# A change to a kernel

A Trainium2 kernel in raw Bass. Each change is traced through the code before it is run; then its result is given, and at the end why.

## The inputs

From the reference program:

~~~python
kernel_name = 'mk_adaln_ffn_d1_seqx_r2_412dc3'
~~~

The reference program's inputs, by name, type and shape:

~~~text
x: float32 [32, 128, 512]
itok_B_0_63: int32 [32]
L0_cond_W: float32 [64, 512, 512]
L0_cond_b: float32 [64, 512]
L0_ffn_w_gate: float32 [1536, 512]
L0_ffn_w_up: float32 [1536, 512]
L0_ffn_w_down: float32 [512, 1536]
~~~

## The kernel

This version passes the check below. Parts that the changes do not touch are left out, as marked.

~~~python
from contextlib import ExitStack
import concourse.bass as bass
from concourse import mybir
B, S, H = 32, 128, 512
CATS = 64
INNER = 1536
BLOCK = 32
P = 128
CHUNK = 512
CHUNKS = B * S // CHUNK
BPC = CHUNK // S
KH = H // P
NT = INNER // P
ROW = NT * CHUNK
PIECE_TILES = 3
PIECE = PIECE_TILES * CHUNK
Q = NT // PIECE_TILES
PIECES = Q * CHUNKS
WCOLS = INNER * H // P
WBLOCKS = WCOLS // BLOCK
TILE_BLOCKS = 512 // BLOCK
SLICES = 3
WSLICES = WCOLS // 512
BANKS = 6
PASS1 = (6, 5, 6, 5, 6, 6, 0, 0)
LEAD = 8
RING = 4
SPILLED = 19
KEPT = PIECES - SPILLED
AHEAD = 6
PASS2 = {5: (0, 0, 3, 4), 6: (4, 4, 4, 4), 7: (4, 4, 1, 0)}
MSLOTS = 4
ACT_MAG = 3
ACT_QMAX = 32767.0
W_QMAX = 7.0
TINY = 1e-12
ROUND = 1.5 * 2.0 ** 23
ROUND32 = ROUND * 32
RMAX = bass.bass_isa.ReduceOp.max
def adaln_ffn(nc, x, cats, cond_w, cond_b, w_gate, w_up, w_down, out):
    f32, f16, i16 = mybir.dt.float32, mybir.dt.float16, mybir.dt.int16
    i32, u16, bf16 = mybir.dt.int32, mybir.dt.uint16, mybir.dt.bfloat16
    ALU, ACT, AX = mybir.AluOpType, mybir.ActivationFunctionType, mybir.AxisListType
    gate_dram = nc.dram_tensor("gate_scratch", (PIECES, P, PIECE), f32, kind="Internal").ap()
    up_dram = nc.dram_tensor("up_scratch", (PIECES, P, PIECE), f32, kind="Internal").ap()
    prod_dram = nc.dram_tensor("product_scratch", (SPILLED, P, PIECE), f32, kind="Internal").ap()
    ctx = ExitStack()
    with ctx:
        arena = ctx.enter_context(nc.sbuf_tensor("arena", [P, 207 * 1024], mybir.dt.uint8))
        base = nc.sbuf_base - 207 * 1024
        def place(name, offset, shape, dt):
            return nc.alloc_sbuf_tensor_at(name, [P] + shape, dt, offset=base + offset)
        K = 1024
        wt_gate = place("wt_gate", 0, [2, KH, INNER], f16)
# ... lines 55 to 65 left out
        act_codes = place("act_codes", 0, [PIECES, PIECE], i16)
        wt_up = place("wt_up", 96 * K, [2, KH, INNER], f16)
        wt_down = place("wt_down", 120 * K, [2, NT, H], f16)
        w_ring = place("w_ring", 96 * K, [BPC, KH, H], f32)
        x_ring = place("x_ring", 128 * K, [BPC, H], f32)
        xt = place("xt", 136 * K, [2, KH, S], f32)
        R = 144 * K
        wf = place("wf", R, [WSLICES, 512], f32)
        ws = place("ws", R + 24 * K, [SLICES, 512], f32)
        wparts = place("wparts", R + 30 * K, [SLICES, 2, 512], f16)
        stage = place("stage", R + 36 * K, [2, PIECE_TILES, CHUNK], f32)
        gate_ring = place("gate_ring", R, [RING, PIECE], f32)
# ... lines 78 to 93 left out
        C = R + 56 * K
        wstep = place("wstep", C, [3, WBLOCKS], f32)
        wrecip = place("wrecip", C + 2304, [3, WBLOCKS], f32)
        ident32 = place("ident32", C + 4608, [P], f32)
        ident16 = place("ident16", C + 5120, [P], f16)
        bias = place("bias", C + 5376, [B, KH], f32)
        cat_f = place("cat_f", C + 5888, [B], f32)
# ... lines 101 to 107 left out
        NS = 48
# ... lines 109 to 111 left out
        def cond_chunk_at(i):
            last = isinstance(i, int) and i == CHUNKS - 1
            return cond_last[:, 0:1, :, :] if last else cond_head[:, bass.ds(i, 1), :, :]
        def xq_at(i, part):
            last = isinstance(i, int) and i == CHUNKS - 1
            return xq_last[:, 0:1, part, :, :] if last else xq_head[:, bass.ds(i, 1), part, :, :]
        def act_piece(n):
            return act_codes[:, bass.ds(n, 1), :].rearrange("p a n -> p (a n)")
        def gate_piece(j):
            return (j + LEAD) % PIECES
        def product_at(j):
            if j >= PIECES - RING:
                return gate_ring[:, j % RING, :]
            return prod_ring[:, j % RING, :] if j < SPILLED + RING else prod_kept[:, j - SPILLED - RING, :]
        def back_slot(k):
            return (k + RING) % AHEAD
        def up_slot(p):
            return (p + AHEAD - 1) % AHEAD
        def max_piece(k):
            return (k - 2) % PIECES if k < 2 else k if k < PIECES - 2 else k - PIECES + 2
        def up_again(q):
            return up_ring[:, up_slot(PIECES - 4 + q % 2), :]
        def gate_again(q):
            return (gate_odd if q % 2 else gate_even)[:, :]
        def o_slot(h, q):
            if h == 0:
                return o_even[:, q, :, :, :]
            return o_odd_head[:, q, :, :, :] if q < Q // 2 else o_odd_tail[:, q - Q // 2, :, :, :]
        def stored(n, side):
            return 16 * (PIECES // 2 * side + Q // 2 * (n // Q) + n % Q // 2 + 1)
        def mag_by_act(j):
            return j % ACT_MAG == 0
        def mags_to(j):
            return sum(mag_by_act(i) == mag_by_act(j) for i in range(j + 1))
        def due(count, at, of):
            return -(-(at + 1) * count // of) + -at * count // of
        names = iter(range(NS))
        def scalar_column():
            n = next(names)
            return scal[:, n:n + 1]
        psum = [ctx.enter_context(nc.psum_tensor(f"bank{n}", [P, CHUNK], f32)) for n in range(6)]
        wt_bank = ctx.enter_context(nc.psum_tensor("wt_bank", [P, 2, KH, P], f16))
        bias_bank = ctx.enter_context(nc.psum_tensor("bias_bank", [P, 512], f32))
        def down_bank(h, r):
            if h == 0:
                return psum[r][:, :]
            if r < 2:
                return psum[BPC + r][:, :]
            if r == 2:
                return wt_bank[:, :, :, :].rearrange("p h k n -> p (h k n)").bitcast(f32)
            return bias_bank[:, :]
        def sem(name):
            return ctx.enter_context(nc.semaphore(name))
        idx_in, bias_in, wgate_in, wup_in = sem("idx_in"), sem("bias_in"), sem("wgate_in"), sem("wup_in")
        w_in = [sem(f"w_in{n}") for n in range(BPC)]
        x_in = [sem(f"x_in{n}") for n in range(BPC)]
        consts, idents = sem("consts"), sem("idents")
        onehot_made, bias_summed, bias_ready = sem("onehot_made"), sem("bias_summed"), sem("bias_ready")
        x_turned, x_copied = sem("x_turned"), sem("x_copied")
        cond_done, cond_copied = sem("cond_done"), sem("cond_copied")
        w_scaled, w_rounded, w_stepped = sem("w_scaled"), sem("w_rounded"), sem("w_stepped")
        w_high, w_low, w_turned, wt_ready = sem("w_high"), sem("w_low"), sem("w_turned"), sem("wt_ready")
        wscale_ready = sem("wscale_ready")
        wblocks_maxed = sem("wblocks_maxed")
        wdown_tile_in, wdown_maxed = sem("wdown_tile_in"), sem("wdown_maxed")
        wdown_in = [sem(f"wdown_in{m}") for m in range(KH)]
        xcode_made, xhigh_made, xq_ready = sem("xcode_made"), sem("xhigh_made"), sem("xq_ready")
        tile_done, tile_copied, piece_maxed = sem("tile_done"), sem("tile_copied"), sem("piece_maxed")
        part_maxed = sem("part_maxed")
        stage_out = [sem(f"stage_out{n}") for n in range(2)]
        gate_in = [sem(f"gate_in{n}") for n in range(RING)]
        code_made, sig_made, sigq_made = sem("code_made"), sem("sig_made"), sem("sigq_made")
        neg_made, mag_vector, mag_scalar = sem("neg_made"), sem("mag_vector"), sem("mag_scalar")
        product_made = sem("product_made")
        product_out = [sem(f"product_out{n}") for n in range(RING)]
        back_in = [sem(f"back_in{n}") for n in range(AHEAD)]
        act_made = sem("act_made")
        up_in = [sem(f"up_in{n}") for n in range(AHEAD)]
        umag_made, max_used = sem("umag_made"), sem("max_used")
        up_again_in = [sem(f"up_again_in{n}") for n in range(2)]
# ... lines 192 to 212 left out
        R_X, R_GATE, R_ACT, R_UP, R_PROD = 1, 2, 3, 4, 5
# ... lines 214 to 218 left out
        def piece_rows(dram, n):
            return dram[bass.ds(n, 1), :, :].rearrange("a p n -> (a p) n")
        def held(eng, value):
            if not isinstance(value, int):
                eng.compute_val(value)
            return value
        block = ctx.enter_context(nc.Block())
        @block.sync
        def _(sp):
            def load_x_batch(i, r, first):
                b = BPC * i + r
                if not first:
                    turned = held(sp, b - BPC + 1)
                    sp.wait_ge(idx_in, 16)
                    sp.wait_ge(x_turned, turned)
                sp.dma_start(x_ring[:, r, :],
                             x_flat[bass.ds(b, 1), :, :].rearrange("a s d -> (a s) d")).then_inc(x_in[r], 16)
            def load_w_batch(i, r, first):
                b = BPC * i + r
                cat = sp.value_load(cat_id[0:1, bass.ds(b, 1)], min_val=0, max_val=CATS - 1)
                sp.wait_ge(idx_in, 16)
                if not first:
                    sp.wait_ge(cond_done, b - BPC + 1)
                sp.dma_start(w_ring[:, r, :, :],
                             cond_w[bass.ds(cat, 1), :, :].rearrange("a (k p) h -> p (a k) h", p=P))\
                    .then_inc(w_in[r], 16)
            sp.dma_start(cat_id[0:1, :], cats.rearrange("(a n) -> a n", a=1)).then_inc(idx_in, 16)
            load_x_batch(0, 0, True)
            sp.wait_ge(idx_in, 16)
            for r in range(BPC):
                load_w_batch(0, r, True)
                if r < BPC - 1:
                    load_x_batch(0, r + 1, True)
            def load_chunk(i, gate_part):
                for r in range(BPC):
                    load_x_batch(i, r, False)
                    load_w_batch(i, r, False)
                    if gate_part is not None and r % 2 == 1:
                        at = SLICES * (gate_part + r // 2)
                        sp.dma_start(wf[:, at:at + SLICES, :], wg_view[:, at:at + SLICES, :]).then_inc(wgate_in, 16)
            load_chunk(1, 0)
            load_chunk(2, 2)
            with sp.Fori(3, CHUNKS) as i:
                load_chunk(i, None)
            sp.wait_ge(w_stepped, WSLICES)
            sp.dma_start(wf[:, :, :], wu_view).then_inc(wup_in, 16)
            with sp.Fori(0, KH) as m:
                sp.wait_ge(idx_in, 16)
                sp.wait_ge(wdown_maxed, m + 1)
                sp.dma_start(wd_tile[:, :], wd_view[:, bass.ds(m, 1), :].rearrange("p a i -> p (a i)"))\
                    .then_inc(wdown_tile_in, 16)
            sp.wait_ge(w_stepped, 2 * WSLICES)
            for m in range(KH):
                sp.dma_start(wf_down[:, m, :], wd_view[:, m, :]).then_inc(wdown_in[m], 16)
            def load_gate(j):
                n = gate_piece(j)
                sp.wait_ge(stage_out[n % Q % 2], stored(n, 0))
                sp.dma_start(gate_ring[:, j % RING, :], piece_rows(gate_dram, n)).then_inc(gate_in[j % RING], 16)
            def store_product(j):
                sp.wait_ge(product_made, j + 1)
                sp.dma_start(piece_rows(prod_dram, j), prod_ring[:, j % RING, :]).then_inc(product_out[j % RING], 16)
            sp.wait_ge(w_scaled, 3 * WSLICES)
            for j in range(RING):
                load_gate(j)
# ... lines 283 to 302 left out
            def load_gate_again(n, q):
                sp.dma_start(gate_again(q), piece_rows(gate_dram, n)).then_inc(gate_again_in[q % 2], 16)
            def load_again(n, q):
                sp.dma_start(up_again(q), piece_rows(up_dram, n)).then_inc(up_again_in[q % 2], 16)
                load_gate_again(n, q)
            def load_x(b, r):
                sp.dma_start(x_res[:, r % 2, :], x_flat[bass.ds(b, 1), :, :].rearrange("a s d -> (a s) d"))\
                    .then_inc(xres_in[r % 2], 16)
            for n in range(2):
# ... lines 312 to 321 left out
            for n in range(Q + 1, 2 * Q + 1):
                sp.wait_ge(ucode_made, n + 1)
                sp.wait_ge(sgn_made, n + 1)
                load_again(n + 2, n)
            def finish_chunk(i, pairs_left, last):
                for r in range(BPC):
                    if r < pairs_left:
# ... lines 329 to 335 left out
                    sp.wait_ge(y_made, made)
                    sp.dma_start(out[bass.ds(BPC * i + r, 1), :, :].rearrange("a s h -> (a s) h"),
                                 y_out[:, r % 2, :]).then_inc(y_out_done[r % 2], 16)
                    if not last or r < 2:
                        load_x(BPC * i + r + 2, r)
            with sp.Fori(0, CHUNKS - 3) as i:
                finish_chunk(i, BPC, False)
            finish_chunk(CHUNKS - 3, 1, False)
            finish_chunk(CHUNKS - 2, 0, False)
            finish_chunk(CHUNKS - 1, 0, True)
            for r in range(2):
                sp.wait_ge(y_out_done[r], 16 * B // 2)
        @block.gpsimd
        def _(pool):
            nc.gpsimd.iota(part_i[:, :], pattern=[[0, 1]], base=0, channel_multiplier=1).then_inc(consts, 1)
            nc.gpsimd.memset(ident32[:, :], 0.0).then_inc(idents, 1)
            nc.gpsimd.memset(ident16[:, :], 0.0).then_inc(idents, 1)
            pool.wait_ge(idents, 2)
            for ident in (ident32, ident16):
                nc.gpsimd.affine_select(out=ident[:, :], in_=ident[:, :], compare_op=ALU.not_equal, fill=1.0,
                                        base=0, pattern=[[-1, P]], channel_multiplier=1).then_inc(idents, 1)
            def over_partitions(which):
                pool.wait_ge(part_max, which + 1)
                nc.gpsimd.partition_all_reduce(am[which], pm[which], P, RMAX).then_inc(all_max, 1)
            for which in range(PROD + 1):
                over_partitions(which)
        @block.scalar
        def _(act):
            act.dma_start(cat_row[0:CATS, :], cats.rearrange("(a n) -> a n", a=1).to_broadcast([CATS, B]))\
                .then_inc(bias_in, 16)
            act.dma_start(bias_rows[0:CATS, :], cond_b).then_inc(bias_in, 16)
            def copy_xt(i, r, first):
                b = BPC * i + r
                act.wait_ge(x_turned, b + 1)
                if not first or r >= 2:
                    act.wait_ge(cond_done, b - 1)
                nc.scalar.activation(xt[:, r % 2, :, :], psum[4 + r % 2][:, :].rearrange("p (k s) -> p k s", k=KH),
                                     ACT.Copy).then_inc(x_copied, 1)
            def high_part(w, it, j, first):
                n = WSLICES * w + SLICES * it + j
                act.wait_ge(w_stepped, n + 1)
                if not first:
                    act.wait_ge(w_turned, n - SLICES + 1)
                nc.scalar.activation(wparts[:, j, 0, :], ws[:, j, :], ACT.Copy, scale=w_mul[w])\
                    .then_inc(w_high, 1)
            def copy_wt(w, it, j):
                n = WSLICES * w + SLICES * it + j
                act.wait_ge(w_turned, n + 1)
                if w < 2:
                    dst = (wt_gate, wt_up)[w][:, :, :, bass.ds((SLICES * it + j) * P, P)]
                else:
                    dst = wt_down[:, :, 4 * j:4 * j + 4, bass.ds(it * P, P)]
                nc.scalar.activation(dst, wt_bank[:, :, :, :], ACT.Copy).then_inc(wt_ready, 1)
            def cond_chunk(i, first, weights, first_slice=False):
                for r in range(BPC):
                    copy_xt(i, r, first)
                    if weights and r == 0 and not first_slice:
                        copy_wt(0, i - 5, SLICES - 1)
                    if weights and r >= 1:
                        high_part(0, i - 4, r - 1, first_slice)
                    if weights and r >= 2:
                        copy_wt(0, i - 4, r - 2)
            cond_chunk(0, True, False)
            with act.Fori(1, 4) as i:
                cond_chunk(i, False, False)
            act.wait_ge(wscale_ready, 1)
            cond_chunk(4, False, True, True)
            with act.Fori(5, CHUNKS) as i:
                cond_chunk(i, False, True)
            copy_wt(0, KH - 1, SLICES - 1)
            def copy_tile(i, n, first, dram, side):
                q, t = n // PIECE_TILES, NT * i + n
                done = 16 * (Q // 2) * i + 16 * (q // 2)
                if n % PIECE_TILES == 0 and (not first or q >= 2):
                    act.wait_ge(stage_out[q % 2], done)
                    act.wait_ge(piece_maxed, Q * i + q - 1)
                act.wait_ge(tile_done, t + 1)
                nc.scalar.activation(stage[:, q % 2, n % PIECE_TILES, :], psum[n % BANKS][:, :], ACT.Copy)\
                    .then_inc(tile_copied, 1)
                if n % PIECE_TILES == PIECE_TILES - 1:
                    act.wait_ge(tile_copied, t + 1)
                    act.dma_start(piece_rows(dram, Q * i + q - side * PIECES),
                                  stage[:, q % 2, :, :].rearrange("p t c -> p (t c)")).then_inc(stage_out[q % 2], 16)
            def gate_chunk(i, first, w, late):
                it = i if w == 1 else i - 4
                for n in range(NT):
                    copy_tile(i, n, first, gate_dram, 0)
                    if late:
                        if n == 7:
                            act.wait_ge(wscale_ready, w + 1)
                        if 7 <= n < 7 + SLICES:
                            high_part(w, it, n - 7, False)
                        if n >= NT - SLICES:
                            copy_wt(w, it, n - NT + SLICES)
                    else:
                        if n % 4 == 1:
                            high_part(w, it, n // 4, False)
                        if n % 4 == 3:
                            copy_wt(w, it, n // 4)
            gate_chunk(0, True, 1, True)
            with act.Fori(1, 4) as i:
                gate_chunk(i, False, 1, False)
            gate_chunk(4, False, 2, True)
            with act.Fori(5, CHUNKS) as i:
                gate_chunk(i, False, 2, False)
            def gate_code(j):
                act.wait_ge(scale_ready, R_GATE)
                act.wait_ge(gate_in[j % RING], 16 * (j // RING) + 16)
                if j >= 2:
                    act.wait_ge(sig_made, j - 1)
                    act.wait_ge(mag_scalar if mag_by_act(j - 2) else mag_vector, mags_to(j - 2))
                nc.scalar.activation(code[:, j % 2, :], gate_ring[:, j % RING, :], ACT.Copy, scale=k_g)\
                    .then_inc(code_made, 1)
            def sigmoid(j):
                act.wait_ge(code_made, j + 1)
                if j >= 2:
                    act.wait_ge(sigq_made, j - 1)
                nc.scalar.activation(sig[:, j % 2, :], code[:, j % 2, :], ACT.Sigmoid, scale=s_g)\
                    .then_inc(sig_made, 1)
            def code_magnitude(j):
                act.wait_ge(code_made, j + 1)
                if j >= 2:
                    act.wait_ge(product_made, j - 1)
                nc.scalar.activation(cmag[:, j % 2, :], code[:, j % 2, :], ACT.Abs).then_inc(mag_scalar, 1)
            j = 0
            for c in range(CHUNKS):
                for n in range(NT):
                    copy_tile(CHUNKS + c, n, False, up_dram, 1)
                    if j < PIECES and due(PASS1[c], n, NT):
                        if j == 0:
                            gate_code(0)
                        if j + 1 < PIECES:
                            gate_code(j + 1)
                        sigmoid(j)
                        if mag_by_act(j):
                            code_magnitude(j)
                        j += 1
            assert j == PIECES
            def up_magnitude(k):
                if k < 2:
                    src = stage[:, k, :, :].rearrange("p t c -> p (t c)")
                else:
                    act.wait_ge(up_in[up_slot(k - 2)], 16 * ((k - 2) // AHEAD) + 16)
                    src = up_ring[:, up_slot(k - 2), :]
                if k >= MSLOTS:
                    act.wait_ge(max_used, k - MSLOTS + 1)
                nc.scalar.activation(umag[:, k % MSLOTS, :], src, ACT.Abs, scale=k_u).then_inc(umag_made, 1)
            act.wait_ge(scale_ready, R_UP)
            for k in range(PIECES):
                up_magnitude(k)
            def up_codes(i, first):
                for q in range(Q):
                    act.wait_ge(gate_again_in[q % 2], 32 * i + (16 if q < 2 else 32))
                    if not first or q >= 2:
                        act.wait_ge(signed_made, Q * i + q - 1)
                    nc.scalar.activation(sgn[:, q % 2, :], gate_again(q), ACT.Sign).then_inc(sgn_made, 1)
                    if not first or q >= 2:
                        act.wait_ge(up_again_in[q % 2], 32 * i + (0 if q < 2 else 16))
                    if not first or q >= 2:
                        act.wait_ge(o_ready, Q * i + q - 1)
                    nc.scalar.activation(ocode[:, q % 2, :], up_again(q), ACT.Copy, scale=k_u)\
                        .then_inc(ucode_made, 1)
            act.wait_ge(umag_made, PIECES)
            up_codes(0, True)
            with act.Fori(1, CHUNKS) as i:
                up_codes(i, False)
        @block.tensor
        def _(pe):
            pe.wait_ge(idents, 4)
            def turn_x(i, r, first):
                b = BPC * i + r
                pe.wait_ge(x_in[r], 16 * i + 16)
                if not first or r >= 2:
                    pe.wait_ge(x_copied, b - 1)
                for k in range(KH):
                    mm = nc.tensor.transpose(psum[4 + r % 2][:, k * S:(k + 1) * S],
                                             x_ring[:, r, k * P:(k + 1) * P], ident32[:, :])
                mm.then_inc(x_turned, 1)
            def cond_matmul(i, r, first):
                b = BPC * i + r
                pe.wait_ge(x_copied, b + 1)
                pe.wait_ge(w_in[r], 16 * i + 16)
                if not first:
                    pe.wait_ge(cond_copied, b - BPC + 1)
                for m in range(KH):
                    for k in range(KH):
                        mm = nc.tensor.matmul(psum[r][:, m * S:(m + 1) * S], w_ring[:, r, k, m * P:(m + 1) * P],
                                              xt[:, r % 2, k, :], start=(k == 0), stop=(k == KH - 1))
                mm.then_inc(cond_done, 1)
            def turn_w(w, it, j, first):
                n = WSLICES * w + SLICES * it + j
                pe.wait_ge(w_low, n + 1)
                if not first:
                    pe.wait_ge(wt_ready, n)
                for h in range(2):
                    for k in range(4):
                        mm = nc.tensor.transpose(wt_bank[:, h, k, :], wparts[:, j, h, k * P:(k + 1) * P], ident16[:, :])
                mm.then_inc(w_turned, 1)
            def cond_chunk(i, first, last, weights):
                for r in range(BPC):
                    if r < BPC - 1:
                        turn_x(i, r + 1, first)
                    elif not last:
                        turn_x(i + 1, 0, False)
                    cond_matmul(i, r, first)
                    if weights and r >= 1:
                        turn_w(0, i - 4, r - 1, isinstance(i, int) and i == 4 and r == 1)
            turn_x(0, 0, True)
            pe.wait_ge(onehot_made, 1)
            for m in range(KH):
                mm = nc.tensor.matmul(bias_bank[:, m * B:(m + 1) * B], bias_rows[0:CATS, m * P:(m + 1) * P],
                                      onehot[0:CATS, :], start=True, stop=True)
            mm.then_inc(bias_summed, 1)
            cond_chunk(0, True, False, False)
            with pe.Fori(1, 4) as i:
                cond_chunk(i, False, False, False)
            cond_chunk(4, False, False, True)
            with pe.Fori(5, CHUNKS - 1) as i:
                cond_chunk(i, False, False, True)
            cond_chunk(CHUNKS - 1, False, True, True)
            def tile_matmul(i, c, n, wt, first):
                t = NT * i + n
                if not first or n >= BANKS:
                    pe.wait_ge(tile_copied, t - BANKS + 1)
                bank = psum[n % BANKS]
                for k in range(KH):
                    if first and n == 0:
                        pe.wait_ge(xq_ready, k + 1)
                    w_hi, w_lo = (wt[:, h, k, n * P:(n + 1) * P] for h in range(2))
                    x_hi, x_lo = (xq_at(c, h)[:, :, k, :].rearrange("p a s -> p (a s)") for h in range(2))
                    nc.tensor.matmul(bank[:, :], w_hi, x_hi, start=(k == 0), stop=False)
                    nc.tensor.matmul(bank[:, :], w_hi, x_lo, start=False, stop=False)
                    mm = nc.tensor.matmul(bank[:, :], w_lo, x_hi, start=False, stop=(k == KH - 1))
                mm.then_inc(tile_done, 1)
            def gate_chunk(i, w, late):
                it = i if w == 1 else i - 4
                first = isinstance(i, int) and i == 0
                if not first:
                    pe.wait_ge(xq_ready, KH + i)
                for n in range(NT):
                    tile_matmul(i, i, n, wt_gate, first)
                    if late and n >= NT - SLICES:
                        turn_w(w, it, n - NT + SLICES, False)
                    if not late and n % 4 == 3:
                        turn_w(w, it, n // 4, False)
            pe.wait_ge(wt_ready, WSLICES)
            gate_chunk(0, 1, True)
            with pe.Fori(1, 4) as i:
                gate_chunk(i, 1, False)
            gate_chunk(4, 2, True)
            with pe.Fori(5, CHUNKS - 1) as i:
                gate_chunk(i, 2, False)
            gate_chunk(CHUNKS - 1, 2, False)
            with pe.Fori(0, CHUNKS - 1) as i:
                for n in range(NT):
                    tile_matmul(CHUNKS + i, i, n, wt_up, False)
            for n in range(NT):
                tile_matmul(2 * CHUNKS - 1, CHUNKS - 1, n, wt_up, False)
            def down_tile(h, q, r, t):
                k, bank = PIECE_TILES * q + t, down_bank(h, r)
                o_hi, o_lo = (o_slot(h, q)[:, part, t, r * P:(r + 1) * P] for part in range(2))
                nc.tensor.matmul(bank, o_hi, wt_down[:, 0, k, :], start=(k == 0), stop=False)
                nc.tensor.matmul(bank, o_hi, wt_down[:, 1, k, :], start=False, stop=False)
                return nc.tensor.matmul(bank, o_lo, wt_down[:, 0, k, :], start=False, stop=(k == NT - 1))
            def first_piece():
                for t in range(PIECE_TILES):
                    if t < PIECE_TILES - 1:
                        pe.wait_ge(third_ready, t + 1)
                    else:
                        pe.wait_ge(o_ready, 1)
                    for r in range(BPC):
                        mm = down_tile(0, 0, r, t)
                mm.then_inc(piece_used, 1)
            def down_quarter(i, h, q, first):
                pe.wait_ge(o_ready, Q * i + q + 1)
                for r in range(BPC):
                    if q == 0 and not first:
                        pe.wait_ge(y_made, BPC * (i - 2) + r + 1)
                    for t in range(PIECE_TILES):
                        mm = down_tile(h, q, r, t)
                    if q == Q - 1:
                        mm.then_inc(out_done, 1)
                if q < Q - 1:
                    mm.then_inc(piece_used, 1)
            pe.wait_ge(tile_copied, 2 * NT * CHUNKS)
            for h in range(2):
                for q in range(Q):
                    if h == 0 and q == 0:
                        first_piece()
                    else:
                        down_quarter(h, h, q, True)
            with pe.Fori(1, CHUNKS // 2) as pair:
                for h in range(2):
                    for q in range(Q):
                        down_quarter(2 * pair + h, h, q, False)
        @block.vector
        def _(dve):
            steps = [0]
            def link(ins):
                steps[0] += 1
                ins.then_inc(scalar_step, 1)
                dve.wait_ge(scalar_step, steps[0])
            V = nc.vector
# ... lines 639 to 644 left out
            def weight_steps(w, which):
                link(V.tensor_scalar(wstep[:, w, :], wstep[:, w, :], 1.0 / W_QMAX, TINY, ALU.mult, ALU.max))
                link(V.reciprocal(wrecip[:, w, :], wstep[:, w, :]))
                V.tensor_reduce(pm[which], wstep[:, w, :], AX.X, ALU.max).then_inc(part_max, 1)
            def weight_scale(w, which):
                dve.wait_ge(all_max, which + 1)
                mul_i, div_i, e_i = (a.bitcast(i32) for a in (w_mul[w], w_div[w], tmp[1]))
                link(V.tensor_scalar(tmp[0], am[which], W_QMAX, None, ALU.mult))
                link(V.tensor_scalar(e_i, tmp[0].bitcast(i32), 23, None, ALU.logical_shift_right))
                link(V.tensor_scalar(tmp[2].bitcast(i32), e_i, -1.0, 268.0, ALU.mult, ALU.add))
                link(V.tensor_scalar(mul_i, tmp[2].bitcast(i32), 23, None, ALU.logical_shift_left))
                link(V.tensor_scalar(tmp[2].bitcast(i32), e_i, 14.0, None, ALU.subtract))
                steps[0] += 1
                V.tensor_scalar(div_i, tmp[2].bitcast(i32), 23, None, ALU.logical_shift_left).then_inc(scalar_step, 1)
                dve.wait_ge(scalar_step, steps[0])
                V.tensor_copy(tmp[0], am[which]).then_inc(wscale_ready, 1)
            def blocks(a, w, it, j):
                at = (SLICES * it + j) * TILE_BLOCKS
                return a[:, w, bass.ds(at, TILE_BLOCKS)].unsqueeze(2).to_broadcast([P, TILE_BLOCKS, BLOCK])
            def quantise_slice(w, it, j):
                n = WSLICES * w + SLICES * it + j
                src = wf[:, bass.ds(SLICES * it + j, 1), :].rearrange("p a (g e) -> p (a g) e", e=BLOCK)
                dst = ws[:, j, :].rearrange("p (g e) -> p g e", e=BLOCK)
                V.tensor_tensor(dst, src, blocks(wrecip, w, it, j), ALU.mult).then_inc(w_scaled, 1)
                dve.wait_ge(w_scaled, n + 1)
                V.tensor_scalar(ws[:, j, :], ws[:, j, :], ROUND, ROUND, ALU.add, ALU.subtract).then_inc(w_rounded, 1)
                dve.wait_ge(w_rounded, n + 1)
                V.tensor_tensor(dst, dst, blocks(wstep, w, it, j), ALU.mult).then_inc(w_stepped, 1)
            def low_part(w, it, j):
                n = WSLICES * w + SLICES * it + j
                dve.wait_ge(w_high, n + 1)
                V.scalar_tensor_tensor(out=wparts[:, j, 1, :], in0=ws[:, j, :], scalar=w_mul[w], in1=wparts[:, j, 0, :],
                                       op0=ALU.mult, op1=ALU.subtract).then_inc(w_low, 1)
            def add_bias(i, r):
                b = BPC * i + r
                dve.wait_ge(cond_done, b + 1)
                V.tensor_tensor(cond_chunk_at(i)[:, :, :, r * S:(r + 1) * S].rearrange("p a k s -> p (a k) s"),
                                psum[r][:, :].rearrange("p (k s) -> p k s", k=KH),
                                bias[:, bass.ds(b, 1), :].rearrange("p a k -> p (a k)").unsqueeze(2).to_broadcast([P, KH, S]),
                                ALU.add).then_inc(cond_copied, 1)
            def cond_chunk(i, weights, between=None):
                for r in range(BPC):
                    if weights and r < SLICES:
                        quantise_slice(0, i - 4, r)
                    if weights and r >= 1:
                        low_part(0, i - 4, r - 1)
                    add_bias(i, r)
                    if between:
                        between(r)
                dve.wait_ge(cond_copied, BPC * i + BPC)
                V.tensor_reduce(cond_max[:, bass.ds(i, 1)],
                                cond_chunk_at(i).rearrange("p a k s -> p (a k s)"),
                                AX.X, ALU.max, apply_absolute_value=True)
            dve.wait_ge(bias_summed, 1)
            link(V.tensor_copy(bias[:, :, :], bias_bank[:, 0:KH * B].rearrange("p (k b) -> p b k", k=KH)))
            cond_chunk(0, False)
            def gate_blocks(m):
                dve.wait_ge(wgate_in, 16 * m + 16)
                part = WBLOCKS // KH
                V.tensor_reduce(wstep[:, 0, m * part:(m + 1) * part],
                                wf[:, SLICES * m:SLICES * (m + 1), :].rearrange("p n (g e) -> p (n g) e", e=BLOCK),
                                AX.X, ALU.max, apply_absolute_value=True).then_inc(wblocks_maxed, 1)
            def after_chunk_3(r):
                if r == 0:
                    gate_blocks(3)
                if r == 1:
                    dve.wait_ge(wblocks_maxed, KH)
                    weight_steps(0, WG)
                if r == 3:
                    weight_scale(0, WG)
            cond_chunk(1, False, lambda r: gate_blocks(0) if r == 3 else None)
            cond_chunk(2, False, lambda r: gate_blocks(r // 2 + 1) if r % 2 == 1 else None)
            cond_chunk(3, False, after_chunk_3)
            with dve.Fori(4, CHUNKS - 1) as i:
                cond_chunk(i, True)
            def last_max(r):
                if r >= BPC - 2:
                    dve.wait_ge(cond_copied, B - BPC + r + 1)
                    old = (BPC - 1) * S
                    cols = slice(0, old) if r == BPC - 2 else slice(old, CHUNK)
                    at = CHUNKS - 1 if r == BPC - 2 else CHUNKS
                    link(V.tensor_reduce(cond_max[:, at:at + 1], cond_last[:, 0, :, cols], AX.XY, ALU.max,
                                         apply_absolute_value=True))
            for r in range(BPC):
                if r < SLICES:
                    quantise_slice(0, CHUNKS - 5, r)
                if r >= 1:
# ... lines 732 to 738 left out
            def split_codes(i, k=None):
                ks = slice(0, KH) if k is None else slice(k, k + 1)
                code = xcode[:, ks.start * CHUNK:ks.stop * CHUNK]
                count = KH + i if k is None else k + 1
                high, low = (xq_at(i, h)[:, :, ks, :].rearrange("p a k s -> p (a k s)") for h in range(2))
                V.tensor_scalar(high, code, ROUND32, ROUND32, ALU.add, ALU.subtract).then_inc(xhigh_made, 1)
                dve.wait_ge(xhigh_made, count)
                V.tensor_tensor(low, code, high, ALU.subtract).then_inc(xq_ready, 1)
                dve.wait_ge(xq_ready, count)
            def x_codes(i):
                whole = cond_chunk_at(i).rearrange("p a k s -> p (a k s)")
                V.tensor_scalar(xcode[:, :], whole, k_x, None, ALU.mult).then_inc(xcode_made, 1)
                dve.wait_ge(xcode_made, i + 1)
                split_codes(i)
            def piece_max(i, q, side):
                dve.wait_ge(tile_copied, NT * (CHUNKS * side + i) + PIECE_TILES * (q + 1))
                V.tensor_reduce(tile_max[:, side, bass.ds(Q * i + q, 1)], stage[:, q % 2, :, :].rearrange("p t c -> p (t c)"),
                                AX.X, ALU.max, apply_absolute_value=True).then_inc(piece_maxed, 1)
            def last_piece_max(side):
                for n, (a, b) in enumerate(((0, PIECE_TILES - 1), (PIECE_TILES - 1, PIECE_TILES))):
                    dve.wait_ge(tile_copied, NT * CHUNKS * (side + 1) - PIECE_TILES + b)
                    V.tensor_reduce(tile_max[:, side, PIECES - 1 + n:PIECES + n],
                                    stage[:, 1, a:b, :].rearrange("p t c -> p (t c)"),
                                    AX.X, ALU.max, apply_absolute_value=True)\
                        .then_inc(piece_maxed if n else part_maxed, 1)
            def down_blocks(i):
                dve.wait_ge(wdown_tile_in, 16 * i + 16)
                V.tensor_reduce(wstep[:, 2, bass.ds(i * (WBLOCKS // KH), WBLOCKS // KH)],
                                wd_tile[:, :].rearrange("p (g e) -> p g e", e=BLOCK),
                                AX.X, ALU.max, apply_absolute_value=True).then_inc(wdown_maxed, 1)
            def gate_chunk(i, w):
                it = i if w == 1 else i - 4
                last = isinstance(i, int) and i == CHUNKS - 1
                if not last:
                    x_codes(i + 1)
                for q in range(Q):
                    if q < SLICES:
                        quantise_slice(w, it, q)
                        low_part(w, it, q)
                    if last and q == Q - 1:
                        last_piece_max(0)
                    else:
                        piece_max(i, q, 0)
                if w == 1:
                    down_blocks(i)
# ... lines 784 to 822 left out
            def step_from_max(which, values, unit, step, factor, meanwhile=None):
                V.tensor_reduce(pm[which], values, AX.X, ALU.max).then_inc(part_max, 1)
                if meanwhile:
                    meanwhile()
                dve.wait_ge(all_max, which + 1)
                link(V.tensor_scalar(tmp[0], am[which], unit, 1.0 / ACT_QMAX, ALU.mult, ALU.mult))
                link(V.tensor_scalar(step, tmp[0], TINY, None, ALU.max))
                link(V.reciprocal(tmp[1], step))
                V.tensor_scalar(factor, tmp[1], unit, None, ALU.mult).then_inc(scale_ready, 1)
# ... lines 832 to 839 left out
            def code_magnitude(j):
                dve.wait_ge(code_made, j + 1)
                if j >= 2:
                    dve.wait_ge(product_made, j - 1)
                V.tensor_scalar(cmag[:, j % 2, :], code[:, j % 2, :], -1.0, None, ALU.mult).then_inc(neg_made, 1)
                dve.wait_ge(neg_made, mags_to(j))
                V.tensor_tensor(cmag[:, j % 2, :], code[:, j % 2, :], cmag[:, j % 2, :], ALU.max).then_inc(mag_vector, 1)
            def max_step(j):
# ... lines 848 to 858 left out
                if SPILLED + RING <= j < PIECES - RING:
                    at = j - SPILLED - RING
                    dve.wait_ge(tile_done, NT * (CHUNKS + -(-(6 * at + 6) // 8)))
                V.tensor_tensor_reduce(product_at(j), cmag[:, j % 2, :], sigq[:, :], 1.0, 0.0, ALU.mult, ALU.max,
                                       p_max[:, j:j + 1]).then_inc(product_made, 1)
            def act_step(m):
                n = gate_piece((SPILLED + m) % PIECES)
                used = -(-(3 * (n + 1) - 24) // 8)
                if used > 0 and 3 * n < 80:
                    dve.wait_ge(tile_done, NT * (CHUNKS + min(used, CHUNKS - 1)))
                if m >= RING:
                    dve.wait_ge(act_made, m - 2)
# ... lines 871 to 907 left out
            def product_max(k):
                dve.wait_ge(umag_made, k + 1)
                if k >= 2:
                    dve.wait_ge(max_used, k - 1)
                V.tensor_tensor_reduce(junk[:, k % 2, :], act_piece(max_piece(k)), umag[:, k % MSLOTS, :], 1.0, 0.0,
                                       ALU.mult, ALU.max, o_max[:, k:k + 1]).then_inc(max_used, 1)
# ... lines 914 to 917 left out
            def signed_up(i, q):
                dve.wait_ge(ucode_made, Q * i + q + 1)
                dve.wait_ge(sgn_made, Q * i + q + 1)
                V.tensor_tensor(ocode[:, q % 2, :], ocode[:, q % 2, :], sgn[:, q % 2, :], ALU.mult).then_inc(signed_made, 1)
            step_from_max(PROD, o_max[:, :], c_o, s_o, k_o, lambda: signed_up(0, 0))
            dve.wait_ge(scale_ready, R_PROD)
            def first_codes():
                dve.wait_ge(signed_made, 1)
                for t in range(PIECE_TILES):
                    cols, last = slice(t * CHUNK, (t + 1) * CHUNK), t == PIECE_TILES - 1
                    high, low = (o_slot(0, 0)[:, part, t, :] for part in range(2))
                    V.scalar_tensor_tensor(out=ocode[:, 0, cols], in0=act_codes[:, 0, cols], scalar=k_o,
                                           in1=ocode[:, 0, cols], op0=ALU.mult, op1=ALU.mult)\
                        .then_inc(prod_used if last else third_coded, 1)
                    dve.wait_ge(prod_used if last else third_coded, 1 if last else t + 1)
                    V.tensor_scalar(high, ocode[:, 0, cols], ROUND32, ROUND32, ALU.add, ALU.subtract)\
                        .then_inc(ohigh_made if last else third_high, 1)
                    dve.wait_ge(ohigh_made if last else third_high, 1 if last else t + 1)
                    V.tensor_tensor(low, ocode[:, 0, cols], high, ALU.subtract)\
                        .then_inc(o_ready if last else third_ready, 1)
                signed_up(0, 1)
                V.tensor_scalar(k_y, s_o, w_div[2], None, ALU.mult).then_inc(ky_made, 1)
            def product_codes(i, q, h, first, last=False):
                n = Q * i + q
                high, low = (o_slot(h, q)[:, part, :, :].rearrange("p t c -> p (t c)") for part in range(2))
# ... lines 943 to 956 left out
            def finish_tile(i, r, h, first):
                dve.wait_ge(out_done, BPC * i + r + 1)
                dve.wait_ge(xres_in[r % 2], 32 * i + (16 if r < 2 else 32))
                if not first or r >= 2:
                    dve.wait_ge(y_out_done[r % 2], 32 * i + (0 if r < 2 else 16))
                V.scalar_tensor_tensor(out=y_out[:, r % 2, :], in0=down_bank(h, r), scalar=k_y, in1=x_res[:, r % 2, :],
                                       op0=ALU.mult, op1=ALU.add).then_inc(y_made, 1)
# ... lines 964 to 969 left out
            dve.wait_ge(ky_made, 1)
            def down_pair(pair, first, last):
                for h in range(2):
                    i = 2 * pair + h
                    for q in range(Q):
                        product_codes(i, q, h, False, last and h == 1)
                        finish_tile(i - 2, q, h, first and h == 0)
# ... lines 977 to 983 left out
_INS = ['x', 'itok_B_0_63', 'L0_cond_W', 'L0_cond_b', 'L0_ffn_w_gate', 'L0_ffn_w_up', 'L0_ffn_w_down']
_OUTS = [((B, S, H), 'float32')]
def kernel(**inputs):
# ... lines 987 to 992 left out
    for name in _INS:
        a = _np.ascontiguousarray(inputs[name])
        arrays[f"in_{name}_dram"] = a
        args.append(nc.dram_tensor(f"in_{name}_dram", a.shape, _mybir.dt.from_np(a.dtype), kind="ExternalInput").ap())
    for i, (shape, dtype) in enumerate(_OUTS):
        dt = _mybir.dt.from_np(_np.dtype(dtype))
        args.append(nc.dram_tensor(f"out_{i}_dram", shape, dt, kind="ExternalOutput").ap())
# ... lines 1000 to 1004 left out
~~~

## The check

Each version is built for the chip and then run in the instruction-level simulator with its race detector on. The run must end, and the outputs must be finite and agree with the reference within bounds. A version can fail by a data race, a semaphore race, a deadlock, NaN or inf, wrong values, a read of memory that it has not written, or a refusal by the build. The simulator fills memory that was never written with NaN and refuses most reads of bytes that still belong to an earlier tile.

## Change 1, to the kernel above

~~~diff
--- before.py
+++ after.py
@@ -170,7 +170,7 @@
         x_turned, x_copied = sem("x_turned"), sem("x_copied")
         cond_done, cond_copied = sem("cond_done"), sem("cond_copied")
         w_scaled, w_rounded, w_stepped = sem("w_scaled"), sem("w_rounded"), sem("w_stepped")
-        w_high, w_low, w_turned, wt_ready = sem("w_high"), sem("w_low"), sem("w_turned"), sem("wt_ready")
+        w_high, w_low, wt_ready = sem("w_high"), sem("w_low"), sem("wt_ready")
         wscale_ready = sem("wscale_ready")
         wblocks_maxed = sem("wblocks_maxed")
         wdown_tile_in, wdown_maxed = sem("wdown_tile_in"), sem("wdown_maxed")
@@ -375,26 +375,27 @@
                 n = WSLICES * w + SLICES * it + j
                 act.wait_ge(w_stepped, n + 1)
                 if not first:
-                    act.wait_ge(w_turned, n - SLICES + 1)
+                    act.wait_ge(wt_ready, 32 * (n - SLICES + 1))
                 nc.scalar.activation(wparts[:, j, 0, :], ws[:, j, :], ACT.Copy, scale=w_mul[w])\
                     .then_inc(w_high, 1)
-            def copy_wt(w, it, j):
+            def turn_wt(w, it, j):
                 n = WSLICES * w + SLICES * it + j
-                act.wait_ge(w_turned, n + 1)
-                if w < 2:
-                    dst = (wt_gate, wt_up)[w][:, :, :, bass.ds((SLICES * it + j) * P, P)]
-                else:
-                    dst = wt_down[:, :, 4 * j:4 * j + 4, bass.ds(it * P, P)]
-                nc.scalar.activation(dst, wt_bank[:, :, :, :], ACT.Copy).then_inc(wt_ready, 1)
+                act.wait_ge(w_low, n + 1)
+                for h in range(2):
+                    if w < 2:
+                        dst = (wt_gate, wt_up)[w][:, h, :, bass.ds((SLICES * it + j) * P, P)]
+                    else:
+                        dst = wt_down[:, h, 4 * j:4 * j + 4, bass.ds(it * P, P)]
+                    act.dma_start(dst, wparts[:, j, h, :], transpose=True).then_inc(wt_ready, 16)
             def cond_chunk(i, first, weights, first_slice=False):
                 for r in range(BPC):
                     copy_xt(i, r, first)
                     if weights and r == 0 and not first_slice:
-                        copy_wt(0, i - 5, SLICES - 1)
+                        turn_wt(0, i - 5, SLICES - 1)
                     if weights and r >= 1:
                         high_part(0, i - 4, r - 1, first_slice)
                     if weights and r >= 2:
-                        copy_wt(0, i - 4, r - 2)
+                        turn_wt(0, i - 4, r - 2)
             cond_chunk(0, True, False)
             with act.Fori(1, 4) as i:
                 cond_chunk(i, False, False)
@@ -402,7 +403,7 @@
             cond_chunk(4, False, True, True)
             with act.Fori(5, CHUNKS) as i:
                 cond_chunk(i, False, True)
-            copy_wt(0, KH - 1, SLICES - 1)
+            turn_wt(0, KH - 1, SLICES - 1)
             def copy_tile(i, n, first, dram, side):
                 q, t = n // PIECE_TILES, NT * i + n
                 done = 16 * (Q // 2) * i + 16 * (q // 2)
@@ -426,12 +427,12 @@
                         if 7 <= n < 7 + SLICES:
                             high_part(w, it, n - 7, False)
                         if n >= NT - SLICES:
-                            copy_wt(w, it, n - NT + SLICES)
+                            turn_wt(w, it, n - NT + SLICES)
                     else:
                         if n % 4 == 1:
                             high_part(w, it, n // 4, False)
                         if n % 4 == 3:
-                            copy_wt(w, it, n // 4)
+                            turn_wt(w, it, n // 4)
             gate_chunk(0, True, 1, True)
             with act.Fori(1, 4) as i:
                 gate_chunk(i, False, 1, False)
@@ -522,37 +523,23 @@
                         mm = nc.tensor.matmul(psum[r][:, m * S:(m + 1) * S], w_ring[:, r, k, m * P:(m + 1) * P],
                                               xt[:, r % 2, k, :], start=(k == 0), stop=(k == KH - 1))
                 mm.then_inc(cond_done, 1)
-            def turn_w(w, it, j, first):
-                n = WSLICES * w + SLICES * it + j
-                pe.wait_ge(w_low, n + 1)
-                if not first:
-                    pe.wait_ge(wt_ready, n)
-                for h in range(2):
-                    for k in range(4):
-                        mm = nc.tensor.transpose(wt_bank[:, h, k, :], wparts[:, j, h, k * P:(k + 1) * P], ident16[:, :])
-                mm.then_inc(w_turned, 1)
-            def cond_chunk(i, first, last, weights):
+            def cond_chunk(i, first, last):
                 for r in range(BPC):
                     if r < BPC - 1:
                         turn_x(i, r + 1, first)
                     elif not last:
                         turn_x(i + 1, 0, False)
                     cond_matmul(i, r, first)
-                    if weights and r >= 1:
-                        turn_w(0, i - 4, r - 1, isinstance(i, int) and i == 4 and r == 1)
             turn_x(0, 0, True)
             pe.wait_ge(onehot_made, 1)
             for m in range(KH):
                 mm = nc.tensor.matmul(bias_bank[:, m * B:(m + 1) * B], bias_rows[0:CATS, m * P:(m + 1) * P],
                                       onehot[0:CATS, :], start=True, stop=True)
             mm.then_inc(bias_summed, 1)
-            cond_chunk(0, True, False, False)
-            with pe.Fori(1, 4) as i:
-                cond_chunk(i, False, False, False)
-            cond_chunk(4, False, False, True)
-            with pe.Fori(5, CHUNKS - 1) as i:
-                cond_chunk(i, False, False, True)
-            cond_chunk(CHUNKS - 1, False, True, True)
+            cond_chunk(0, True, False)
+            with pe.Fori(1, CHUNKS - 1) as i:
+                cond_chunk(i, False, False)
+            cond_chunk(CHUNKS - 1, False, True)
             def tile_matmul(i, c, n, wt, first):
                 t = NT * i + n
                 if not first or n >= BANKS:
@@ -567,25 +554,18 @@
                     nc.tensor.matmul(bank[:, :], w_hi, x_lo, start=False, stop=False)
                     mm = nc.tensor.matmul(bank[:, :], w_lo, x_hi, start=False, stop=(k == KH - 1))
                 mm.then_inc(tile_done, 1)
-            def gate_chunk(i, w, late):
-                it = i if w == 1 else i - 4
+            def gate_chunk(i):
                 first = isinstance(i, int) and i == 0
                 if not first:
                     pe.wait_ge(xq_ready, KH + i)
                 for n in range(NT):
                     tile_matmul(i, i, n, wt_gate, first)
-                    if late and n >= NT - SLICES:
-                        turn_w(w, it, n - NT + SLICES, False)
-                    if not late and n % 4 == 3:
-                        turn_w(w, it, n // 4, False)
-            pe.wait_ge(wt_ready, WSLICES)
-            gate_chunk(0, 1, True)
-            with pe.Fori(1, 4) as i:
-                gate_chunk(i, 1, False)
-            gate_chunk(4, 2, True)
-            with pe.Fori(5, CHUNKS - 1) as i:
-                gate_chunk(i, 2, False)
-            gate_chunk(CHUNKS - 1, 2, False)
+            pe.wait_ge(wt_ready, 32 * WSLICES)
+            gate_chunk(0)
+            with pe.Fori(1, CHUNKS - 1) as i:
+                gate_chunk(i)
+            gate_chunk(CHUNKS - 1)
+            pe.wait_ge(wt_ready, 64 * WSLICES)
             with pe.Fori(0, CHUNKS - 1) as i:
                 for n in range(NT):
                     tile_matmul(CHUNKS + i, i, n, wt_up, False)
@@ -617,6 +597,7 @@
                         mm.then_inc(out_done, 1)
                 if q < Q - 1:
                     mm.then_inc(piece_used, 1)
+            pe.wait_ge(wt_ready, 96 * WSLICES)
             pe.wait_ge(tile_copied, 2 * NT * CHUNKS)
             for h in range(2):
                 for q in range(Q):
~~~

### Trace

1. The diff, in order.
 - The semaphore `w_turned` disappears.
 - `high_part` now waits `wt_ready >= 32 * (n - SLICES + 1)`.
 - `copy_wt`, an ACT copy out of `wt_bank`, becomes `turn_wt`: two ACT-queue transposing DMAs from `wparts[:, j, h, :]` into `wt_gate`, `wt_up` or `wt_down`, each `.then_inc(wt_ready, 16)`.
 - The callers in `cond_chunk` and `gate_chunk` are renamed.
 - On PE, `turn_w` goes with its waits on `w_low` and `wt_ready`, and the chunk loops are merged.
 - PE waits become `32 * WSLICES`, a new `64 * WSLICES` before the up tiles, and a new `96 * WSLICES` before the down tiles.

2. Counts. `WCOLS = 1536 * 512 / 128 = 6144`, so `WSLICES = 12`; three weights give slices n = 0..35. Each slice adds 32, so the full totals are 384, 768 and 1152. These agree with the three PE waits.

3. Is the transposing DMA legal? The source is f16, two bytes, on 128 partitions; the destination is SBUF and the issuer is ACT. The Trainium skill's DMA page asks for HWDGE, a 2-byte type, a partition count that is a multiple of 16 and 32-byte alignment. Offsets inside `wparts` are multiples of 1024 bytes and destination column offsets are multiples of 256 bytes. The shapes are `[128, 512]` in and `[128, 4, 128]` out. The intended map is out[p, k, s] = in[s, 128k + p], as the eight PE transposes gave. The Trainium skill does not say whether this folded output is taken. That remains a risk, not a finding. Only ACT issues transposes, so there is no second transposing stream.

4. Do the DMAs read written bytes? For slice n, ACT writes part 0 and increments `w_high`; DVE's `low_part` waits `w_high, n + 1`, writes part 1 and increments `w_low`; `turn_wt` waits `w_low, n + 1`. Both halves are complete before either DMA is issued. Closed.

5. Can the destinations be overwritten while PE still reads old data? `wt_up` at 96K..120K and `wt_down` at 120K..144K cover `w_ring`, `x_ring` and `xt`. The first write to `wt_up` comes after ACT's `copy_tile(0, 9, ...)`, which waits `tile_done >= 10`. PE issues that tile after all `cond_matmul`s, and the tensor page gives matmuls program-order completion. The removed `w_turned` order is replaced here by `tile_done`.

6. Deadlock? In `gate_chunk(0, True, 1, True)`, `high_part` runs at n = 7, 8, 9 for slices 12, 13, 14 and waits 320, 352, 384. Slices 0..11 have all been issued by then, through `turn_wt(0, KH - 1, SLICES - 1)`. `turn_wt` waits on `w_low`, which the old PE turn also needed before `w_turned` could rise. The DVE side of this chunk is in `late_chunk`, left out and unchanged. The changed waits add no dependence on PE, so no new cycle arises.

7. Is the shared count `wt_ready` sound? For i = 5, `high_part(0, 1, 0)` has n = 3 and waits for 32. Slices 0, 1 and 2 have all been issued, six DMAs. Engine completions of slices 1 and 2 can help fill 32 on silicon, since the DMA page says completion is not FIFO per issuing engine and two DMAs in flight should not share a semaphore. Against that, the passing `wgate_in` is also shared by several sync-queue DMAs: part 1 is issued with no wait on part 0, and DVE waits 16 for part 0. The check therefore appears to take increments of one queue as ordered, although hardware would not promise it. This is a possible semaphore fault, weaker as the first report.

8. Who waits for the last reads of `wparts`? Formerly `copy_wt(2, 3, 2)` waited `w_turned >= 36` on ACT, so PE had finished reading `wparts` before ACT left the gate phase. Now the last `high_part`, n = 35, waits 32 * 33 = 1056, covering slices 0..32 at most. Slices 33, 34 and 35 are issued in `gate_chunk` i = 7 at n = 3, 7, 11. The only wait for all 1152 is PE's `96 * WSLICES`, after every up tile has been issued. It orders nothing on ACT or DVE during the first pass.

9. Could another wait cover them? At n = 11, `copy_tile` issues the store of q = 3 to `stage_out[1]`, and only then does `turn_wt(2, 3, 2)` issue slice 35. The next ACT work is `copy_tile(8, 0)`, waiting `stage_out[0]` for the store of q = 2. Then `due(6, 0, 12)` is 1, so `gate_code(0)` and `gate_code(1)` follow at once, waiting `scale_ready` and `gate_in`. `scale_ready` comes from gate maxima, and `gate_in` from loads gated by `w_scaled >= 36` and `stage_out`. None is raised by slice 35's transposes; even a FIFO reading of the ACT queue leaves them after the last waited store.

10. Is the memory reused in that pass? `wparts` takes R + 30K to R + 36K (3 * 2 * 512 * 2 = 6144 bytes). `gate_ring` takes R..R + 24K over `wf`, and `stage` R + 36K..R + 48K. Constants start at R + 56K. The placements of `code`, `sig`, `sigq`, `cmag` and `prod_ring` are left out, so the exact overlay cannot be quoted. With `wt_up`, `wt_down`, `stage` and `gate_ring` live and 64 KiB of activation parts for PE, first-pass buffers have few places besides R + 24K..R + 36K. Overlap with the finished weight scratch is the natural reading. Its first writer then has no order with the reads of slice 35.

11. `wt_bank` reuse: `down_bank(1, 2)` now has no earlier transposes or copies to conflict with. `ident16` is simply unused.

12. Weighing. The operands' sources and the destination overlays hold. The strongest fault is the lost release of `wparts`: the last transposing reads have no wait before first-pass scratch is written, so a data race is the forecast. The shared `wt_ready` count and the folded output shape of the transpose are the alternatives.

Verdict before the run: it fails with a data race (chance of passing: 13 in 100).

### Result

The version failed with a semaphore race.

~~~text
SemaphoreRace: Activation (I-1112) waits for semaphore $126 wt_ready >= 32, which can be met by Activation (I-1048) (incremented it to 16), Activation (I-1049) (incremented it to 32) and also by Activation (I-1087) (incremented it to 80), Activation (I-1094) (incremented it to 96): on hardware the wait may pass after either.
~~~

## Trying a fix

Step 7: `high_part(0, 1, 0)` is I-1112, needing slice 0's I-1048 and I-1049; slice 2's I-1087 and I-1094 (80, 96) can fill its 32. One `wt_ready` per slot `j` cures this at ACT, and PE's waits change with it; step 8's missing ACT wait is added.

~~~diff
--- before.py
+++ after.py
@@ -171,5 +171,6 @@
         cond_done, cond_copied = sem("cond_done"), sem("cond_copied")
         w_scaled, w_rounded, w_stepped = sem("w_scaled"), sem("w_rounded"), sem("w_stepped")
-        w_high, w_low, wt_ready = sem("w_high"), sem("w_low"), sem("wt_ready")
+        w_high, w_low = sem("w_high"), sem("w_low")
+        wt_ready = [sem(f"wt_ready{j}") for j in range(SLICES)]
         wscale_ready = sem("wscale_ready")
         wblocks_maxed = sem("wblocks_maxed")
@@ -376,5 +377,5 @@
                 act.wait_ge(w_stepped, n + 1)
                 if not first:
-                    act.wait_ge(wt_ready, 32 * (n - SLICES + 1))
+                    act.wait_ge(wt_ready[j], 32 * (KH * w + it))
                 nc.scalar.activation(wparts[:, j, 0, :], ws[:, j, :], ACT.Copy, scale=w_mul[w])\
                     .then_inc(w_high, 1)
@@ -387,5 +388,5 @@
                     else:
                         dst = wt_down[:, h, 4 * j:4 * j + 4, bass.ds(it * P, P)]
-                    act.dma_start(dst, wparts[:, j, h, :], transpose=True).then_inc(wt_ready, 16)
+                    act.dma_start(dst, wparts[:, j, h, :], transpose=True).then_inc(wt_ready[j], 16)
             def cond_chunk(i, first, weights, first_slice=False):
                 for r in range(BPC):
@@ -440,4 +441,6 @@
             with act.Fori(5, CHUNKS) as i:
                 gate_chunk(i, False, 2, False)
+            for j in range(SLICES):
+                act.wait_ge(wt_ready[j], 96 * KH)
             def gate_code(j):
                 act.wait_ge(scale_ready, R_GATE)
@@ -561,10 +564,12 @@
                 for n in range(NT):
                     tile_matmul(i, i, n, wt_gate, first)
-            pe.wait_ge(wt_ready, 32 * WSLICES)
+            for j in range(SLICES):
+                pe.wait_ge(wt_ready[j], 32 * KH)
             gate_chunk(0)
             with pe.Fori(1, CHUNKS - 1) as i:
                 gate_chunk(i)
             gate_chunk(CHUNKS - 1)
-            pe.wait_ge(wt_ready, 64 * WSLICES)
+            for j in range(SLICES):
+                pe.wait_ge(wt_ready[j], 64 * KH)
             with pe.Fori(0, CHUNKS - 1) as i:
                 for n in range(NT):
@@ -598,5 +603,6 @@
                 if q < Q - 1:
                     mm.then_inc(piece_used, 1)
-            pe.wait_ge(wt_ready, 96 * WSLICES)
+            for j in range(SLICES):
+                pe.wait_ge(wt_ready[j], 96 * KH)
             pe.wait_ge(tile_copied, 2 * NT * CHUNKS)
             for h in range(2):
~~~

Each slot gains 32 per slice, and its next pair is issued only after ACT has waited for all earlier pairs, so ACT and PE waits at 128, 256 and 384 cannot be filled by later increments. The new ACT wait releases `wparts` before the first pass and needs no later PE work. The folded transpose output may still give wrong values, and a left-out use of `wt_ready` would break; these risks weigh heavily. Chance of passing: 52 in 100.

The patched version passed the check.

The run confirms that a count per slot removes the semaphore race and that the folded transposes give right values; the patched version was not run on a chip. It cures the fault and keeps the DMA transposes. ACT's final wait rests on a guess at left-out placements and was not tested alone. It also holds back `copy_tile(8, 0)`, so that copy no longer overlaps the last transposes. Placed just before `gate_code(0)`, the wait would still release `wparts` for every writer that follows ACT's codes; the left-out placements and writers are needed to say more.

## Why change 1 failed

The deciding rule is the Trainium skill's, on its DMA page: completion is not FIFO per issuing engine, and when DMAs in flight share a semaphore, a later one's engine completions can fill an earlier one's count. A chip is exposed too: slice 0's source could be overwritten while it is still read (not run). Before the change PE raised `w_turned`, and its matmuls finish in program order, so one shared count was sound.

The trace in hindsight. Step 7 reached the exact wait and its arithmetic (n = 3, 32, six DMAs), then ranked it below a data race, wrongly, because "The check therefore appears to take increments of one queue as ordered". That was inferred from the unflagged `wgate_in`, without comparing the two cases. For `wgate_in`, DVE reaches its first wait after `cond_done` of batch 7, whose weight load was issued behind part 0; the `wt_ready` wait follows the DMAs with nothing comparable between. Whether that explains the checker's silence is not settled. The DMA page's rule already decided against `wt_ready`.

Steps 8 to 10 name a possible second fault, the lost release of `wparts` before first-pass scratch is written. The overlay was guessed in step 10, and no run shows that fault. In the patched version a writer that follows ACT's first codes would not meet it: after its last `gate_chunk`, ACT waits `wt_ready[j], 96 * KH`, which is 384, all of each slot's increments.

The folded output, left as a risk in step 3, is taken by the build, and the values pass the check.

To carry over. When a compute engine's increments are replaced by DMA increments on one semaphore, list at each wait every DMA on it that may have been issued by then, whichever engine waits. A DMA that the waited value does not count is safe when its increments are ordered after the wait, or after the increments that the value counts. If they are ordered after neither, and the counted increments may still be outstanding at the wait, they can help meet it too early, even from the same queue.
